# A change to a kernel

A Trainium2 kernel in raw Bass. Each change is traced through the code before it is run; then its result is given, and at the end why.

## The inputs

From the reference program:

~~~python
kernel_name = 'mk_recurrent_d1_jaxref_r8_47ee75'
~~~

The reference program's inputs, by name, type and shape:

~~~text
L0_attn_x: float32 [4, 512, 256]
L0_attn_log_decay: float32 [16]
L0_attn_Wq: float32 [256, 256]
L0_attn_Wk: float32 [256, 256]
L0_attn_Wv: float32 [256, 256]
L0_attn_Wo: float32 [256, 256]
L0_attn_Wg1: float32 [256, 16]
L0_attn_Wg2: float32 [16, 256]
L0_attn_norm_w: float32 [256]
L0_ffn_input2: float32 [256, 256]
L0_ffn_scale: float32 []
L0_ffn_scale1: float32 []
~~~

## The kernel

This version passes the check below. Parts that the changes do not touch are left out, as marked.

~~~python
from contextlib import ExitStack
import concourse.bass as bass
from concourse import mybir
F32 = mybir.dt.float32
F32R = mybir.dt.float32r
BF16 = mybir.dt.bfloat16
I32 = mybir.dt.int32
ALU = mybir.AluOpType
ACT = mybir.ActivationFunctionType
AX_X = mybir.AxisListType.X
P = 128
EPS = 1e-5
def layer_kernel(nc, x, log_decay, Wq, Wk, Wv, Wo, Wg1, Wg2, norm_w, W2, scale, scale1, out):
    B, N, D = x.shape
    H = log_decay.shape[0]
    E = D // H
    NB = N // P
    KH = D // P
    HH = H // KH
    C = P // 2
    GR = Wg1.shape[1]
    S = 2
    T = S * P
    W = KH * T
    PAIRS = B // S
    STEPS = PAIRS * NB
# ... lines 27 to 32 stand in the diff
    with ExitStack() as ctx:
        def sb(name, shape, dt=F32):
            return ctx.enter_context(nc.sbuf_tensor(name, shape, dt))
        def sem(name):
            return ctx.enter_context(nc.semaphore(name))
        x_sb = sb("x_sb", [P, B * NB, D])
        w_f32 = sb("w_f32", [P, 3, KH, D])
        w_hi = sb("w_hi", [P, 3, KH, D], F32R)
        w_lo = sb("w_lo", [P, 3, KH, D], F32R)
        wo_f32 = sb("wo_f32", [P, KH, D])
        wo_scaled = sb("wo_scaled", [P, KH, D])
        wo_hi = sb("wo_hi", [P, KH, D], F32R)
        wo_lo = sb("wo_lo", [P, KH, D], F32R)
# ... lines 46 to 48 left out
        wg1_b = sb("wg1_b", [P, KH, P], F32R)
        wg2_f32 = sb("wg2_f32", [P, D])
        wg2_hi = sb("wg2_hi", [P, D], F32R)
        minus_53 = sb("minus_53", [P, 1])
        minus_third = sb("minus_third", [P, 1])
# ... lines 54 to 60 stand in the diff
        w2_f32 = sb("w2_f32", [P, KH, D])
        w2_y = sb("w2_y", [P, KH, D])
        w2_m = sb("w2_m", [P, KH, D])
        w2_q = sb("w2_q", [P, KH, D], BF16)
        w2_over = sb("w2_over", [P, KH, D], BF16)
        w2_fp8 = sb("w2_fp8", [P, KH, D], BF16)
# ... lines 67 to 92 left out
        head_sum = sb("head_sum", [P, KH, P])
# ... lines 94 to 121 left out
        gate_tanh = sb("gate_tanh", [P, 2, 2, 4 * C])
        ffn_silu = sb("ffn_silu", [P, 3, S * D])
# ... lines 124 to 131 left out
        og = sb("og", [P, 2, 2, 4 * C])
        og_sq = sb("og_sq", [P, 2, 4 * C])
# ... lines 134 to 139 left out
        sg = sb("sg", [P, 2, S * D])
        y = sb("y", [P, 3, S, D])
        b_s = ctx.enter_context(nc.psum_tensor("b_s", [P, 1024], F32))
        b_o = ctx.enter_context(nc.psum_tensor("b_o", [P, 1024], F32))
        b_x = ctx.enter_context(nc.psum_tensor("b_x", [P, 512], F32))
        b_q = ctx.enter_context(nc.psum_tensor("b_q", [P, 512], F32))
        b_kv = ctx.enter_context(nc.psum_tensor("b_kv", [P, 1024], F32))
        b_k = b_kv[:, 0:512]
        b_v = b_kv[:, 512:1024]
        ps_score = [b_s[:, 0:512], b_s[:, 512:1024], b_o[:, 0:512], b_o[:, 512:1024]]
        ps_over = b_s[:, 0:W]
        ps_ffn = b_s[:, 0:512].rearrange("p (s n) -> p s n", s=S)
        ps_gate = b_s[:, 512:1024].rearrange("p (k t) -> p k t", k=KH)
        ps_o = b_o[:].rearrange("p (c z) -> p c z", c=2)[:, :, 0:256]
        ps_xT = b_x[:].rearrange("p (k t) -> p k t", k=KH)
        ps_sum, rs_var, rs_half, rs_err, rs_full, rs_pair = (b_x[:, m * C:m * C + C] for m in range(6))
        ps_rs = b_x[:].rearrange("p (k t) -> p k t", k=KH)
        ps_q = b_q[:].rearrange("p (k t) -> p k t", k=KH)
        ps_out = b_q[:].rearrange("p (s n) -> p s n", s=S)
        ps_ffn0 = b_q[:].rearrange("p (s n) -> p s n", s=S)
        ps_u = [b[:, 0:W // 2].rearrange("p (k s e) -> p k s e", k=KH, s=S) for b in (b_q, b_k)]
        ps_k = b_k[:].rearrange("p (s n) -> p s n", s=S)
        ps_kT = b_k[:].rearrange("p (k t) -> p k t", k=KH)
        ps_k0 = b_v[:].rearrange("p (s n) -> p s n", s=S)
        ps_v = b_v[:].rearrange("p (s n) -> p s n", s=S)
        ps_g1T = b_v[:, 0:T]
        ps_spread = b_v[:, 0:KH * P].rearrange("p (k t) -> p k t", k=KH)
        ps_u_last = b_x[:, W // 2:W].rearrange("p (k s e) -> p k s e", k=KH, s=S)
        ps_o_last = b_kv[:].rearrange("p (c z) -> p c z", c=2)[:, :, 0:256]
# ... lines 169 to 175 stand in the diff
        s_x = [sem(f"x_loaded_{n}") for n in range(4)]
        s_w = [sem(f"w{name}_loaded") for name in "qkv"]
        s_wg1 = sem("wg1_loaded")
        s_wg2 = sem("wg2_loaded")
        s_w2 = sem("w2_loaded")
        s_wo = sem("wo_loaded")
        s_ld = sem("log_decay_loaded")
        s_scale = [sem(f"scale{n}_loaded") for n in range(2)]
# ... lines 184 to 211 left out
        s_y4 = sem("e4_y_ready")
# ... lines 213 to 234 left out
        s_gate = sem("gate_tanh_ready")
        s_ffnps = sem("ffn_in_psum")
        s_ffn = sem("ffn_silu_ready")
        s_score = sem("scores_in_psum")
        s_probs = sem("probs_ready")
# ... lines 240 to 242 left out
        s_mid = sem("state_mid_ready")
        s_end = sem("state_end_ready")
        s_ownmid = sem("own_mid_ready")
        s_ownend = sem("own_end_ready")
        s_owncross = [[sem(f"own_cross_loaded_{p}_{n}") for n in range(2)] for p in range(PAIRS)]
# ... lines 248 to 258 stand in the diff
        s_on = sem("on_ready")
        s_onlast = sem("last_on_halves_ready")
        s_onhi = sem("on_hi_ready")
        s_onlo = sem("on_lo_ready")
        s_outps = sem("out_in_psum")
        s_sg = sem("sg_ready")
# ... lines 265 to 267 left out
        s_y = sem("y_ready")
        s_stored = [sem(f"y_stored_{n}") for n in range(2)]
        def need(eng, s, v):
            if v > 0:
                eng.wait_ge(s, v)
        def known(n):
            return 0 <= n < STEPS
# ... lines 275 to 278 left out
        def x_tiles(n):
            first = S * NB * pair(n) + pos(n)
            return slice(first, first + NB + 1, NB)
# ... lines 282 to 285 left out
        def masks(n):
            return 4 + 3 * n
# ... lines 288 to 291 left out
        def _(sp):
# ... lines 293 to 296 left out
            sp.dma_start(ld_row[:], log_decay.unsqueeze(0).broadcast_to([P, H])).then_inc(s_ld, 16)
            load_w(0, Wq)
            load_w(1, Wk)
            sp.dma_start(scales[:, 0:1], scale.unsqueeze(0).broadcast_to([P, 1])).then_inc(s_scale[0], 16)
# ... lines 301 to 306 left out
            sp.dma_start(scales[:, 1:2], scale1.unsqueeze(0).broadcast_to([P, 1])).then_inc(s_scale[1], 16)
# ... lines 308 to 313 left out
            for kk in range(KH):
                sp.dma_start(nw_col[:, kk:kk + 1], norm_w[kk * P:kk * P + P].unsqueeze(1)).then_inc(s_wo, 16)
# ... lines 316 to 327 left out
            def store(n):
                sp.wait_ge(s_y, n + 1)
# ... lines 330 to 349 left out
        def _(pool):
# ... lines 351 to 398 left out
            def add_x(n):
                pool.wait_ge(s_sg, n + 1)
                need(pool, s_stored[n % 2], 16 * (n // 2))
                g.tensor_tensor(y[:, n % 2], sg[:, n % 2].rearrange("p (s d) -> p s d", s=S), x_sb[:, x_tiles(n), :], ALU.add).then_inc(s_y, 1)
            def mask_copy(n):
                pool.wait_ge(s_copied, n)
                pool.wait_ge(s_ops, n)
                g.tensor_tensor(probs[:, 1], scores_copy[:].rearrange("p (s z) -> p s z", s=S),
                                decay_mask[:, 1].unsqueeze(1).broadcast_to([P, S, 4 * C]), ALU.mult).then_inc(s_poolprobs, 1)
# ... lines 408 to 416 left out
            g.memset(eps_col[:], EPS).then_inc(s_pool, 1)
# ... lines 418 to 423 left out
            g.affine_select(out=own_head[:], in_=ones_row[:], compare_op=ALU.is_ge, fill=0.0, base=0,
                            pattern=[[-E, HH]], channel_multiplier=1).then_inc(s_pool, 1)
            pool.wait_ge(s_pool, 8)
            g.affine_select(out=own_head[:], in_=own_head[:], compare_op=ALU.is_ge, fill=0.0, base=E - 1,
                            pattern=[[E, HH]], channel_multiplier=-1).then_inc(s_pool, 1)
            pool.wait_ge(s_pool, 9)
            g.tensor_scalar(lag[C:P], lag[C:P], float(C), 1.0, ALU.add, ALU.mult).then_inc(s_lag, 1)
            pool.wait_ge(s_lag, 1)
            g.tensor_scalar(pos_col[0:C], pos_col64[0:C], -float(C), 1.0, ALU.add, ALU.mult).then_inc(s_pool, 1)
            pool.wait_ge(s_pool, 10)
            g.tensor_scalar(pos_col[C:P], pos_col64[C:P], 1.0, 0.0, ALU.mult, ALU.add).then_inc(s_pool, 1)
            pool.wait_ge(s_pool, 11)
            g.memset(head_sum[:], 0.0).then_inc(s_pool, 1)
# ... lines 437 to 464 left out
            for n in range(1, STEPS - 1):
# ... lines 466 to 469 left out
                if n > 1:
                    add_x(n - 2)
# ... lines 472 to 476 left out
                own_state_end(n)
                decay_k(n + 1)
                if known(n + 3):
                    norm_factors(n + 3)
# ... lines 481 to 487 stand in the diff
            def normalise(n):
                u = n % 2
                act.wait_ge(s_shift, n + 1)
                need(act, s_xTps, n - 1)
                tiles = x_tiles(n)
                a.activation(xn[:, u, 0], x_sb[:, tiles.start, :], ACT.Identity, bias=shift[:, u, 0:1], scale=rstd[:, u, 0:1])
                a.activation(xn[:, u, 1], x_sb[:, tiles.start + NB, :], ACT.Identity, bias=shift[:, u, 1:2],
                             scale=rstd[:, u, 1:2]).then_inc(s_xn, 1)
            def high_xT(n):
                act.wait_ge(s_xTps, n + 1)
                need(act, s_vps, n - 1)
                a.activation(xT_hi[:, n % 2], ps_xT, ACT.Copy).then_inc(s_xThi, 1)
            def scale_y(n):
                act.wait_ge(s_xTlo, n + 1)
                need(act, s_e4sum, n - 1)
                a.activation(e4_y[:, n % 2].rearrange("p (k t) -> p k t", k=KH), ps_xT, ACT.Copy, scale=scales[:, 0:1]).then_inc(s_y4, 1)
# ... lines 504 to 507 left out
            def silu_q_parity(n):
                need(act, s_score, n - 1)
                for par in range(2):
                    a.activation(q_par[:, n % 2, par], ps_q, ACT.Silu, scale=head_parity[:, par:par + 1]).then_inc(s_qpar, 1)
            def find_over(n):
                act.wait_ge(s_e4q, n + 1)
                act.wait_ge(s_probs, masks(max(n, 1) - 1))
                need(act, s_ffn, n - 1)
                need(act, s_xqT, n)
                a.activation(ps_over, e4_q[:], ACT.Copy, scale=E4_OVER).then_inc(s_over, 1)
# ... lines 518 to 522 left out
            def silu_v(n):
                act.wait_ge(s_vps, n + 1)
                need(act, s_ops, n - 1)
                dst = v_par[:, n % 2].rearrange("p (q c) -> p q c", q=2)[:, :, 0:W].rearrange("p q (a b e) -> p q a b e", a=H, b=2)[:, :, :, 0, :]
                src = b_v[:].rearrange("p (a b e) -> p b a e", a=H, b=2)
                a.activation(dst, src, ACT.Silu).then_inc(s_v, 1)
            def high_g1(n):
                act.wait_ge(s_g1ps, n + 1)
                need(act, s_gateps, n)
                a.activation(g1T[:], ps_g1T, ACT.Copy).then_inc(s_g1hi, 1)
            def gate(n):
                act.wait_ge(s_gateps, n + 1)
                need(act, s_og, n - 1)
                dst = gate_tanh[:, n % 2].rearrange("p c (z t) -> p z c t", z=KH * S)
                src = ps_gate.rearrange("p k (s c t) -> p (k s) c t", s=S, c=2)
                a.activation(dst, src, ACT.Tanh, scale=0.5).then_inc(s_gate, 1)
            def silu_ffn(n):
                act.wait_ge(s_ffnps, 2 - n if n < 2 else n + 1)
                need(act, s_sg, n - 2)
                src = b_q[:] if n == 0 else ps_score[0]
                a.activation(ffn_silu[:, n % 3], src, ACT.Silu, scale=descale[:, 0:1]).then_inc(s_ffn, 1)
            def copy_kT(n):
                act.wait_ge(s_kTps, n + 1)
                need(act, s_score, n - 1)
                a.activation(kT[:, n % 2], ps_kT, ACT.Copy).then_inc(s_kT, 1)
            def copy_scores(n):
                act.wait_ge(s_score, n + 1)
                need(act, s_poolprobs, n - 1)
                a.activation(scores_copy[:], ps_score[1], ACT.Copy).then_inc(s_copied, 1)
            def square_o(n):
# ... lines 553 to 566 stand in the diff
                a.activation(on_hi[:], on[:, n % 2], ACT.Copy).then_inc(s_onhi, 1)
            def high_w(n):
                act.wait_ge(s_w[n], 16)
                a.activation(w_hi[:, n], w_f32[:, n], ACT.Copy).then_inc(s_whi[n], 1)
            act.wait_ge(s_pool, 4)
            a.activation(table_load[:, 0:1], eps_col[:, 0:1], ACT.Exp)
            for u in range(2):
                a.activation(v_par[:, u], eps_col[:, 0:1].broadcast_to([P, 2 * (W + E)]), ACT.Copy, scale=0.0).then_inc(s_vzero, 1)
            act.wait_ge(s_dvec, 1)
            for half in range(KH):
                a.activation(q_decay[:, half], pos_row[:].rearrange("p b c -> p (b c)"), ACT.Exp,
                             scale=ld_col[:, half:half + 1]).then_inc(s_actc, 1)
            a.activation(chunk_decay[:], ld_col[:], ACT.Exp, scale=float(C)).then_inc(s_actc, 1)
            a.activation(k_decay[:], k_logdecay[:], ACT.Exp).then_inc(s_actc, 1)
            act.wait_ge(s_shift, 1)
            a.activation(xn[:, 0, 0], x_sb[:, x_tiles(0).start, :], ACT.Identity, bias=shift[:, 0, 0:1], scale=rstd[:, 0, 0:1]).then_inc(s_xn, 1)
# ... lines 583 to 598 left out
            a.activation(w2_y[:], w2_f32[:], ACT.Copy, scale=scales[:, 1:2]).then_inc(s_w2q, 1)
# ... lines 600 to 605 left out
            a.activation(wg2_hi[:], wg2_f32[:], ACT.Copy).then_inc(s_g2w, 1)
# ... lines 607 to 617 left out
            a.activation(w2_over[:], w2_q[:], ACT.Copy, scale=E4_OVER).then_inc(s_w2q, 1)
# ... lines 619 to 628 left out
            for kk in range(KH):
                a.activation(wo_scaled[:, kk], wo_f32[:, kk], ACT.Copy, scale=nw_col[:, kk:kk + 1]).then_inc(s_woready, 1)
            for n in range(1, STEPS):
                nxt = known(n + 1)
                if known(n + 2):
                    normalise(n + 2)
                copy_scores(n)
                if nxt:
# ... lines 637 to 641 left out
                    if n == 1:
                        for kk in range(KH):
                            a.activation(wo_hi[:, kk], wo_f32[:, kk], ACT.Copy, scale=nw_col[:, kk:kk + 1]).then_inc(s_woready, 1)
# ... lines 645 to 648 left out
                if known(n + 2):
                    high_xT(n + 2)
                    scale_y(n + 2)
                if nxt:
                    copy_kT(n + 1)
                if nxt:
                    silu_ffn(n + 1)
                if n == STEPS - 2:
                    act.wait_ge(s_ffn, STEPS)
# ... lines 658 to 665 stand in the diff
            def stats(n):
                if n > 0:
                    dve.wait_ge(s_x[n] if n < PAIRS else s_x[2 + pair(n)], 16 if n < PAIRS else 32)
                tiles = x_tiles(n)
                for s in range(S):
# ... lines 671 to 682 left out
            def exponent(n):
                dve.wait_ge(s_y4, n + 1)
# ... lines 685 to 689 left out
            def put_nan(n):
                dve.wait_ge(s_over, n + 1)
                need(dve, s_ffnps, n - 1 if n != 2 else 2)
                v.scalar_tensor_tensor(out=xqT[:, n % 2].rearrange("p k t -> p (k t)"), in0=ps_over, scalar=0.0, in1=e4_q[:],
                                       op0=ALU.mult, op1=ALU.add).then_inc(s_xqT, 1)
# ... lines 695 to 697 left out
            def mask(n, r):
                dve.wait_ge(s_score, n + 1)
                need(dve, s_ops, n)
                v.tensor_tensor(probs[:, r], ps_score[r].rearrange("p (s z) -> p s z", s=S),
                                decay_mask[:, r].unsqueeze(1).broadcast_to([P, S, 4 * C]), ALU.mult).then_inc(s_probs, 1)
            def add_state_mid(n):
# ... lines 704 to 707 left out
                if pos(n) == 0:
                    v.tensor_copy(state_mid[:, p], u_ps[0]).then_inc(s_mid, 1)
                else:
                    dve.wait_ge(s_end, ends(n - PAIRS))
                    for half in range(KH):
                        st = v.scalar_tensor_tensor(out=state_mid[:, p, half], in0=state_end[:, p, half], scalar=chunk_decay[:, half:half + 1],
                                                    in1=u_ps[0][:, half], op0=ALU.mult, op1=ALU.add)
                    st.then_inc(s_mid, 1)
            def add_state_end(n):
# ... lines 717 to 719 left out
                dve.wait_ge(s_mid, mids(n))
                need(dve, s_ownend, n - PAIRS + 1)
                for half in range(KH):
                    st = v.scalar_tensor_tensor(out=state_end[:, p, half], in0=state_mid[:, p, half], scalar=chunk_decay[:, half:half + 1],
                                                in1=ps_u[1][:, half], op0=ALU.mult, op1=ALU.add)
                st.then_inc(s_end, 1)
            def gate_o(n):
                dve.wait_ge(s_ops, n + 1)
# ... lines 728 to 735 stand in the diff
                dve.wait_ge(s_rs, RS_STEPS * n + 1)
                v.tensor_scalar(og_rs[:].bitcast(I32), rs_var.bitcast(I32), -0.5, float(0x5F1FFFF9), ALU.mult, ALU.add).then_inc(s_rs, 1)
            def root_step(n):
                dve.wait_ge(s_rs, RS_STEPS * n + 2)
                v.scalar_tensor_tensor(out=rs_half, in0=og_rs[:], scalar=-0.703952253, in1=rs_var, op0=ALU.mult, op1=ALU.mult).then_inc(s_rs, 1)
                dve.wait_ge(s_rs, RS_STEPS * n + 3)
                v.tensor_tensor(rs_err, rs_half, og_rs[:], ALU.mult).then_inc(s_rs, 1)
                dve.wait_ge(s_rs, RS_STEPS * n + 4)
                v.scalar_tensor_tensor(out=og_rs[:], in0=rs_err, scalar=0.703952253 * 2.38924456, in1=og_rs[:],
                                       op0=ALU.add, op1=ALU.mult).then_inc(s_rs, 1)
            def root_cubic(n):
                dve.wait_ge(s_rs, RS_STEPS * n + 5)
                v.tensor_tensor(rs_half, rs_var, og_rs[:], ALU.mult).then_inc(s_rs, 1)
                dve.wait_ge(s_rs, RS_STEPS * n + 6)
                v.tensor_tensor(rs_err, rs_half, og_rs[:], ALU.mult).then_inc(s_rs, 1)
            def root_full(n):
                dve.wait_ge(s_rs, RS_STEPS * n + 8)
                v.scalar_tensor_tensor(out=rs_full, in0=rs_half, scalar=20.0 / 9.0, in1=og_rs[:], op0=ALU.add, op1=ALU.mult).then_inc(s_rs, 1)
            def root_pair(n):
                dve.wait_ge(s_rs, RS_STEPS * n + 9)
                v.tensor_copy(rs_hi[:], rs_full).then_inc(s_rs, 1)
                dve.wait_ge(s_rs, RS_STEPS * n + 10)
                v.scalar_tensor_tensor(out=rs_pair, in0=rs_hi[:].bitcast(F32), scalar=head_parity[:, 1:2], in1=rs_full,
# ... lines 759 to 761 left out
                v.tensor_tensor(rs_spread[:], rs_pair.unsqueeze(1).broadcast_to([P, 4, C]),
                                own_block[:].unsqueeze(2).broadcast_to([P, 4, C]), ALU.mult).then_inc(s_spread, 1)
            def head_norm(n):
                dve.wait_ge(s_rsps, n + 1)
                dve.wait_ge(s_og, n + 1)
# ... lines 767 to 795 stand in the diff
                                ps_rs_last[s].rearrange("p (k c t) -> p k c t", k=KH, c=2), ALU.mult).then_inc(s_onlast, 1)
            def product_last(s):
                n = STEPS - 1
                dve.wait_ge(s_outps, n * S + s + 1)
                dve.wait_ge(s_ffn, n + 1)
                cols = slice(s * D, s * D + D)
                v.tensor_tensor(ps_prod_last[s], ps_last[s], ffn_silu[:, n % 3, cols], ALU.mult).then_inc(s_lastsg, 1)
            def add_x_last(s):
                n = STEPS - 1
                dve.wait_ge(s_lastsg, s + 1)
                v.tensor_tensor(y[:, 2, s], ps_prod_last[s], x_sb[:, x_tiles(n).start + NB * s, :], ALU.add).then_inc(s_lasty, 1)
            def product(n):
# ... lines 808 to 814 stand in the diff
            dve.wait_ge(s_pool, 9)
            v.tensor_reduce(head_parity[:, 0:1], own_head[:].rearrange("p (a b) -> p a b", b=2)[:, :, 0], AX_X, ALU.add).then_inc(s_hpar, 1)
            v.tensor_tensor(own_block[:], own_head[:].rearrange("p (a b) -> p a b", b=2)[:, :, 0],
                            own_head[:].rearrange("p (a b) -> p a b", b=2)[:, :, 1], ALU.add)
            v.tensor_tensor(own_quad[:], own_head[:, 0:4], own_head[:, 4:8], ALU.add)
            dve.wait_ge(s_hpar, 1)
            v.tensor_scalar(head_parity[:, 1:2], head_parity[:, 0:1], -1.0, 1.0, ALU.mult, ALU.add).then_inc(s_hpar, 1)
            stats(0)
            dve.wait_ge(s_mv, 1)
            v.tensor_scalar(var_eps[:], mean_var[:, 0, :, 1], EPS, None, ALU.add).then_inc(s_ve, 1)
# ... lines 825 to 829 left out
            v.tensor_reduce(ld_col[:], ld_own[:], AX_X, ALU.add)
# ... lines 831 to 838 left out
            for half in range(KH):
                hs = v.tensor_scalar(head_sum[:, half].rearrange("p (j z) -> p j z", j=8)[:, :, half * HH:half * HH + HH],
                                     own_head[:].unsqueeze(1).broadcast_to([P, 8, HH]), 0.5, None, ALU.mult)
# ... lines 842 to 845 left out
            v.tensor_scalar(xn[:, 0, 1], x_sb[:, x_tiles(0).start + NB, :], rstd[:, 0, 1:2], shift[:, 0, 1:2], ALU.mult, ALU.add).then_inc(s_xnfirst, 1)
            low_w(0)
            dve.wait_ge(s_dvec, 2)
            v.tensor_tensor(lag_logdecay[:], lag_clamped[:].unsqueeze(1).broadcast_to([P, H, C]),
                            ld_units[:].unsqueeze(2).broadcast_to([P, H, C]), ALU.mult).then_inc(s_laglog, 1)
# ... lines 851 to 855 left out
            v.tensor_tensor(decay_mask[:].rearrange("p r (i c) -> p (r i) c", i=4), lag_decay[:],
                            not_ahead[:].unsqueeze(1).broadcast_to([P, H, C]), ALU.mult).then_inc(s_decay, 1)
# ... lines 858 to 863 left out
            for w in (wg1_a, wg1_b):
                v.tensor_copy(w[:, :, g1_cols].rearrange("p k (r z) -> p k r z", r=3)[:, :, :, 0:GR],
                              wg1_f32[:].unsqueeze(2).broadcast_to([P, KH, 3, GR])).then_inc(s_g1w, 1)
# ... lines 867 to 880 left out
            v.scalar_tensor_tensor(out=wg2_stack[:], in0=wg2_hi[:].bitcast(F32), scalar=minus_third[:, 0:1], in1=wg2_f32[:],
                                   op0=ALU.mult, op1=ALU.add).then_inc(s_g2w, 1)
# ... lines 883 to 887 left out
            v.tensor_tensor(w2_m[:], w2_y[:], w2_f32[:], ALU.add).then_inc(s_w2sum, 1)
# ... lines 889 to 892 left out
            v.scalar_tensor_tensor(out=w2_q[:], in0=w2_f32[:], scalar=-1.0, in1=w2_m[:], op0=ALU.mult, op1=ALU.add).then_inc(s_w2q, 1)
            low_g1(1)
            v.reciprocal(inv_scales[:], scales[:]).then_inc(s_dvec, 1)
# ... lines 896 to 898 left out
            v.scalar_tensor_tensor(out=w2_fp8[:], in0=w2_over[:], scalar=0.0, in1=w2_q[:], op0=ALU.mult, op1=ALU.add).then_inc(s_w2q, 1)
# ... lines 900 to 906 left out
            v.tensor_scalar(own_first[:], own_block[:], head_parity[:, 0:1], None, ALU.mult).then_inc(s_ownfirst, 1)
            exponent(2)
            magic(2)
            for n in range(1, STEPS - 1):
# ... lines 911 to 923 left out
                if known(n + 3):
                    stats(n + 3)
                if known(n + 2):
                    low_xT(n + 2)
                gate_o(n)
                if known(n + 2):
                    exponent(n + 2)
                    magic(n + 2)
                    product(n - 1)
            n = STEPS - 1
# ... lines 934 to 947 stand in the diff
                product_last(s)
                add_x_last(s)
        @block.tensor
        def _(pe):
            t = nc.tensor
            def transpose_x(n):
# ... lines 954 to 956 left out
                if n == 1:
                    pe.wait_ge(s_y4, 1)
                need(pe, s_on, n - 2)
                if n == 2:
                    pe.wait_ge(s_y4, 2)
                for s in range(S):
                    for kk in range(KH):
                        mm = t.transpose(ps_xT[:, kk, s * P:s * P + P], xn[:, n % 2, s, kk * P:kk * P + P], ident[:])
                mm.then_inc(s_xTps, 1)
            def project_q(n):
                u = n % 2
                pe.wait_ge(s_xThi, n + 1)
                need(pe, s_sg, n - 2)
                need(pe, s_q, n)
                if n == 2:
                    pe.wait_ge(s_ffn, 2)
# ... lines 973 to 978 left out
                for half in range(KH):
                    for kk in range(KH):
                        mm = t.matmul(ps_q[:, half], w_hi[:, 0, kk, half * P:half * P + P], xT_lo[:, u, kk],
                                      start=False, stop=(kk == KH - 1), skip_group_check=True)
                mm.then_inc(s_qps, 1)
            def project_nat(n, s, dst, w):
# ... lines 985 to 989 left out
                for kk in range(KH):
                    mm = t.matmul(dst[:, s], xT_lo[:, u, kk, tok], w_hi[:, w, kk], start=False, stop=(kk == KH - 1), skip_group_check=True)
                return mm
            def project_k(n, s):
                if s == 0:
                    need(pe, s_kT, n)
                mm = project_nat(n, s, ps_k if n > 0 else ps_k0, 1)
                if s == S - 1:
                    mm.then_inc(s_kps, 1)
            def project_v(n, s):
                if s == 0 and n > 0:
                    pe.wait_ge(s_g1lo, n + 1 if n > 1 else 1)
                mm = project_nat(n, s, ps_v, 2)
                if s == S - 1:
                    mm.then_inc(s_vps, 1)
            def project_g1(n):
# ... lines 1006 to 1011 left out
                for kk in range(KH):
                    mm = t.matmul(ps_g1T, wg1_b[:, kk], xT_lo[:, u, kk], start=False, stop=(kk == KH - 1))
                mm.then_inc(s_g1ps, 1)
            def gate(n):
                pe.wait_ge(s_g1lo, n + 1)
                if n < 2:
                    pe.wait_ge(s_probs, masks(0))
# ... lines 1019 to 1021 left out
                for half in range(KH):
                    mm = t.matmul(ps_gate[:, half], wg2_stack[:, half * P:half * P + P], g1T[:], start=(half == 0), stop=True, skip_group_check=True)
                mm.then_inc(s_gateps, 1)
            def ffn(n):
# ... lines 1026 to 1033 left out
                dst = ps_ffn0 if n == 0 else ps_ffn
                for s in range(S):
                    for kk in range(KH):
                        mm = t.matmul(dst[:, s], xqT[:, n % 2, kk, s * P:s * P + P], w2_fp8[:, kk],
                                      start=(s == 0 and kk == 0), stop=(kk == KH - 1), skip_group_check=True)
                mm.then_inc(s_ffnps, 1)
            def transpose_k(n):
                pe.wait_ge(s_k, n + 1)
                need(pe, s_end, min(n, STEPS - PAIRS))
                for s in range(S):
                    for kk in range(KH):
                        mm = t.transpose(ps_kT[:, kk, s * P:s * P + P], k_nat[:, s, kk * P:kk * P + P], ident[:])
                mm.then_inc(s_kTps, 1)
            def scores(n):
# ... lines 1048 to 1054 left out
                for s in range(S):
                    for half in range(KH):
                        for c in range(2):
                            for r in range(4):
                                rows = slice(32 * r, 32 * r + 32)
                                tok = slice(s * P + c * C, s * P + c * C + C)
                                cols = slice((s * KH + half) * 2 * C, (s * KH + half + 1) * 2 * C)
                                mm = t.matmul(ps_score[r][c * C:c * C + C, cols], kT[rows, u, half, tok],
                                              q_par[rows, u, :, half, tok], start=True, stop=True, skip_group_check=True)
                mm.then_inc(s_score, 1)
            def state_steps(n):
# ... lines 1066 to 1072 left out
                else:
                    pe.wait_ge(s_on, n - 1)
                u_ps = ps_u if known(n + 1) else [ps_u_last]
                for half in range(KH):
                    for s in range(S):
                        for quad in range(2):
                            for c in range(2 if pos(n) < NB - 1 else 1):
# ... lines 1080 to 1082 left out
                                mm = t.matmul(u_ps[c][C * quad:C * quad + C, half, s], kd[rows, u, s, half * P + C * quad:half * P + C * quad + C],
                                              heads[:, first:first + 2, :, 0:E], start=True, stop=True, skip_group_check=True)
                mm.then_inc(s_u, 1)
            def from_state(n):
                u = n % 2
                last = n == STEPS - 1
                dst = ps_o_last if last else ps_o
# ... lines 1090 to 1096 left out
                for half in range(KH):
                    for s in range(S):
                        z = (half * S + s) * C
                        for c in (1, 0) if pos(n) > 0 else (1,):
                            for quad in range(2):
                                cols = slice(C * quad, C * quad + C)
                                rows = cols if c == 1 else slice(C - C * quad, P - C * quad)
                                st = own_cross[rows, (pos(n) - 1) % 2, pair(n), half, s] if c == 0 else own_mid[rows, u, half, s]
                                qs = qd_cross[rows, u, half, s] if c == 0 else qd[rows, u, half, s * P + C:s * P + P]
                                t.matmul(dst[cols, c, z:z + C], st, qs, start=(last and half == 0 and s == 0), stop=False,
                                         skip_group_check=True)
            def from_chunk(n, half, s):
                u = n % 2
                last = n == STEPS - 1
                dst = ps_o_last if last else ps_o
                if half == 0 and s == 0:
                    pe.wait_ge(s_probs, masks(n))
                    need(pe, s_poolprobs, n)
                    pe.wait_ge(s_v, n + 1)
                for par in range(2):
                    for r in range(4):
                        for c in range(2):
                            rows = slice(c * C, c * C + C)
                            z = (half * S + s) * C
                            i = (half * 2 + par) * C
                            blk = par * W + (s * HH + half * 4 + r) * 2 * E
                            mm = t.matmul(dst[32 * r:32 * r + 32, c, z:z + C], v_par[rows, u, blk:blk + 2 * E],
                                          probs[rows, r, s, i:i + C],
                                          start=(half == 0 and s == 0 and par == 0 and not last),
                                          stop=(par == 1), skip_group_check=True)
                if half == KH - 1 and s == S - 1:
# ... lines 1128 to 1148 stand in the diff
                dst = ps_rs_last2 if n == STEPS - 2 else ps_rs
                for half in range(KH):
                    mm = t.matmul(dst[:, half], head_spread[:, half], rs_spread[:].rearrange("p j t -> p (j t)"),
# ... lines 1152 to 1158 stand in the diff
                mm.then_inc(s_rsps, 1)
            def project_o(n, s):
                if n == STEPS - 1:
                    pe.wait_ge(s_onlast, s + 1)
                elif s == 0:
                    pe.wait_ge(s_on, n + 1)
                    if known(n + 2):
                        pe.wait_ge(s_mid, mids(n + 1))
                        pe.wait_ge(s_end, ends(n + 1))
                    elif n == STEPS - 2:
                        pe.wait_ge(s_probs, masks(STEPS - 1))
                dst = ps_out[:, s] if n < STEPS - 2 else ps_out_last2[:, s] if n < STEPS - 1 else ps_last[s]
                if n < STEPS - 2:
                    tok = slice(s * P, s * P + P)
                    pe.wait_ge(s_onhi, n + 1)
                    pe.wait_ge(s_woready, 4)
                    for kk in range(KH):
                        t.matmul(dst, on_hi[:, kk, tok], wo_hi[:, kk], start=(kk == 0 and s == 0), stop=False, skip_group_check=True)
                    pe.wait_ge(s_wolo, 1)
                    for kk in range(KH):
                        t.matmul(dst, on_hi[:, kk, tok], wo_lo[:, kk], start=False, stop=False, skip_group_check=True)
                    pe.wait_ge(s_onlo, n + 1)
                    for kk in range(KH):
                        mm = t.matmul(dst, on_lo[:, kk, tok], wo_hi[:, kk], start=False, stop=(kk == KH - 1), skip_group_check=True)
                    mm.then_inc(s_outps, 1)
                    return
                for kk in range(KH):
                    mm = t.matmul(dst, on[:, n % 2, kk, s * P:s * P + P], wo_scaled[:, kk], start=(kk == 0 and (s == 0 or n == STEPS - 1)),
                                  stop=(kk == KH - 1), skip_group_check=True)
                mm.then_inc(s_outps, 1)
            def keep_warm(count, dst):
                for _ in range(count):
                    t.matmul(dst[:, 0:P], ident[:], ident[:], start=True, stop=True)
# ... lines 1192 to 1203 left out
            for half in range(KH):
                for kk in range(KH):
                    mm = t.matmul(ps_kT[:, half], w_hi[:, 1, kk, half * P:half * P + P], xT_lo[:, 0, kk],
                                  start=False, stop=(kk == KH - 1), skip_group_check=True)
            mm.then_inc(s_kTps, 1)
# ... lines 1209 to 1239 left out
            for half in range(KH):
                mm = t.transpose(ps_spread[:, half], head_sum[:, half], ident[:])
            mm.then_inc(s_pec, 1)
            for n in range(1, STEPS - 1):
                scores(n)
                head_sums(n - 1)
# ... lines 1246 to 1252 left out
                state_steps(n)
                from_chunk(n, 0, 0)
                gate(n + 1)
                if known(n + 2):
                    transpose_x(n + 2)
# ... lines 1258 to 1264 stand in the diff
                if not known(n + 2):
                    state_steps(n + 1)
                else:
                    project_o(n - 1, 1)
# ... lines 1269 to 1274 stand in the diff
            from_chunk(n, 0, 1)
# ... lines 1276 to 1286 stand in the diff
            for s in range(S):
                project_o(n, s)
_INS = ['L0_attn_x', 'L0_attn_log_decay', 'L0_attn_Wq', 'L0_attn_Wk', 'L0_attn_Wv', 'L0_attn_Wo', 'L0_attn_Wg1',
        'L0_attn_Wg2', 'L0_attn_norm_w', 'L0_ffn_input2', 'L0_ffn_scale', 'L0_ffn_scale1']
_OUTS = [((4, 512, 256), 'float32')]
# ... lines 1292 to 1310 left out
~~~

## The check

Each version is built for the chip and then run in the instruction-level simulator with its race detector on. The run must end, and the outputs must be finite and agree with the reference within bounds. A version can fail by a data race, a semaphore race, a deadlock, NaN or inf, wrong values, a read of memory that it has not written, or a refusal by the build. The simulator fills memory that was never written with NaN and refuses most reads of bytes that still belong to an earlier tile. The race detector takes semaphore waits and drains, with what follows from them, as order. Queue order serves between TensorE's matmuls and transposes, except in the row-tile case below; on another engine it does not order a compute instruction's write after an earlier compute instruction's read, whatever the distance. It also counts as data races, when nothing orders them, two engines on one PSUM bank and 32-partition quadrant, reads included; two matmuls from different row tiles of one tiling mode into one bank and quadrant; and two Pool instructions in which different Q7 cores both read or both write the same 16 partitions, the cores being counted from each operand's start partition. A wait on an engine's compute instruction covers its earlier compute instructions. Most reads of SBUF or PSUM bytes last written under another tensor's name are refused, padding included.

## Change 1, to the kernel above

~~~diff
--- before.py
+++ after.py
@@ -27,6 +27,7 @@
     RS_STEPS = 11
     assert (P, NB, KH, HH, E, GR, PAIRS) == (128, 4, 2, 8, 16, 16, 2)
     ROOT_SCALE = 0.75 ** (2.0 / 3.0)
+    SQ_LAST = 2.0 ** -30
     E4_MIN = 2.0 ** -6
     E4_MAGIC = 1.5 * 2.0 ** 20
     E4_OVER = (2.0 ** 127) / 232.0
@@ -54,7 +55,10 @@
         root_eps = sb("root_eps", [P, 2])
         root_var = sb("root_var", [P, 2, C])
         root_sqrt = sb("root_sqrt", [P, 2, C])
-        root_inv = sb("root_inv", [P, 2, C])
+        root_inv = sb("root_inv", [P, C])
+        root_square = sb("root_square", [P, C])
+        root_num = sb("root_num", [P, C])
+        out_copy = sb("out_copy", [P, S * D])
         own_first = sb("own_first", [P, 4])
         rs_blocks = sb("rs_blocks", [P, 2, 4, C])
         wg2_stack = sb("wg2_stack", [P, D], F32R)
@@ -169,7 +173,7 @@
         ps_out_last2 = b_o[:, 0:512].rearrange("p (s n) -> p s n", s=S)
         ps_rs_last = [b_x[:, 0:T], b_o[:, 512:512 + T]]
         ps_rs_last2 = b_o[:, 512:1024].rearrange("p (k t) -> p k t", k=KH)
-        ps_sum_last = b_s[:, 0:C]
+        ps_sum_last, root_den, root_inv_den, root_y = (b_s[:, m * C:m * C + C] for m in range(4))
         ps_prod_last = [b_kv[:, 0:D], b_kv[:, 512:512 + D]]
         ps_last = [b_s[:, 0:D], b_s[:, 512:512 + D]]
         s_xfirst = [sem(f"first_x_loaded_{s}") for s in range(S)]
@@ -248,11 +252,17 @@
         s_qdcross = [sem(f"qd_cross_loaded_{n}") for n in range(2)]
         s_ops = sem("o_in_psum")
         s_og = sem("og_ready")
+        s_oglast = sem("last_og_halves_ready")
         s_sq = sem("og_sq_ready")
+        s_sqlast = sem("last_og_sq_halves_ready")
         s_sum = sem("head_sums_in_psum")
         s_rs = sem("og_rs_steps")
         s_sqrt = sem("last_square_roots_ready")
         s_lastrs = sem("last_rs_steps")
+        s_rootsq = sem("last_root_square_ready")
+        s_rootnum = sem("last_root_numerator_ready")
+        s_lastspread = sem("last_rs_blocks_ready")
+        s_outcopied = sem("out_of_second_last_step_copied")
         s_ownfirst = sem("own_first_ready")
         s_spread = sem("rs_spread_ready")
         s_rsps = sem("rs_in_psum")
@@ -481,7 +491,17 @@
             own_state_mid(STEPS - 1)
             mask_copy(STEPS - 1)
             add_x(STEPS - 3)
-            add_x(STEPS - 2)
+            pool.wait_ge(s_sqrt, 3)
+            g.tensor_tensor(root_square[:], root_sqrt[:, 1], root_sqrt[:, 1], ALU.mult).then_inc(s_rootsq, 1)
+            pool.wait_ge(s_rootsq, 1)
+            pool.wait_ge(s_sqrt, 4)
+            g.tensor_tensor(root_num[:], root_square[:], root_var[:, 1], ALU.add).then_inc(s_rootnum, 1)
+            n = STEPS - 2
+            pool.wait_ge(s_outcopied, 1)
+            pool.wait_ge(s_ffn, n + 1)
+            pool.wait_ge(s_y, n)
+            g.tensor_tensor(sg[:, n % 2], out_copy[:], ffn_silu[:, n % 3], ALU.mult).then_inc(s_sg, 1)
+            add_x(n)
         @block.scalar
         def _(act):
             a = nc.scalar
@@ -553,14 +573,27 @@
                 act.wait_ge(s_og, n + 1)
                 need(act, s_sum, n)
                 a.activation(og_sq[:], og[:, n % 2], ACT.Square).then_inc(s_sq, 1)
+            def square_o_last(half):
+                n = STEPS - 1
+                act.wait_ge(s_oglast, half + 1)
+                act.wait_ge(s_sum, n)
+                cols = slice(half * P, half * P + P)
+                a.activation(og_sq[:, :, cols], og[:, n % 2, :, cols], ACT.Square, scale=SQ_LAST).then_inc(s_sqlast, 1)
             def square_w(n):
                 act.wait_ge(s_rs, RS_STEPS * n + 7)
                 a.activation(rs_half, rs_err, ACT.Square, bias=minus_53[:, 0:1]).then_inc(s_rs, 1)
             def square_root(n):
                 act.wait_ge(s_sum, n + 1)
-                src = ps_sum if n < STEPS - 1 else ps_sum_last
-                a.activation(root_sqrt[:, n % 2], src, ACT.Sqrt, bias=root_eps[:, 0:1], scale=ROOT_SCALE * 2.0 / E).then_inc(s_sqrt, 1)
-                a.activation(root_var[:, n % 2], src, ACT.Identity, bias=root_eps[:, 1:2], scale=2.0 / E).then_inc(s_sqrt, 1)
+                a.activation(root_sqrt[:, n % 2], ps_sum, ACT.Sqrt, bias=root_eps[:, 0:1], scale=ROOT_SCALE * 2.0 / E).then_inc(s_sqrt, 1)
+                a.activation(root_var[:, n % 2], ps_sum, ACT.Identity, bias=root_eps[:, 1:2], scale=2.0 / E).then_inc(s_sqrt, 1)
+            def square_root_last(n):
+                act.wait_ge(s_sum, n + 1)
+                a.activation(root_sqrt[:, n % 2], ps_sum_last, ACT.Sqrt, bias=root_eps[:, 1:2], scale=2.0 / E / SQ_LAST ** 2).then_inc(s_sqrt, 1)
+                act.wait_ge(s_lastrs, 5)
+                a.activation(root_var[:, n % 2], ps_sum_last, ACT.Identity, bias=root_eps[:, 1:2], scale=2.0 / E / SQ_LAST ** 2).then_inc(s_sqrt, 1)
+            def copy_out(n):
+                act.wait_ge(s_outps, S * (n + 1))
+                a.activation(out_copy[:].rearrange("p (s n) -> p s n", s=S), ps_out_last2, ACT.Copy).then_inc(s_outcopied, 1)
             def high_on(n):
                 act.wait_ge(s_on, n + 1)
                 need(act, s_outps, S * n)
@@ -658,8 +691,12 @@
                     a.activation(table_load[:, 0:1], eps_col[:, 0:1], ACT.Sqrt)
                 if not nxt:
                     square_root(n - 1)
-                square_o(n)
-            square_root(STEPS - 1)
+                if nxt:
+                    square_o(n)
+            for half in range(KH):
+                square_o_last(half)
+            square_root_last(STEPS - 1)
+            copy_out(STEPS - 2)
         @block.vector
         def _(dve):
             v = nc.vector
@@ -728,8 +765,17 @@
                 dve.wait_ge(s_gate, n + 1)
                 need(dve, s_sq, n)
                 need(dve, s_on, n - 1)
-                v.scalar_tensor_tensor(out=og[:, n % 2], in0=gate_tanh[:, n % 2], scalar=1.0, in1=ps_o if n < STEPS - 1 else ps_o_last,
+                v.scalar_tensor_tensor(out=og[:, n % 2], in0=gate_tanh[:, n % 2], scalar=1.0, in1=ps_o,
                                        op0=ALU.add, op1=ALU.mult).then_inc(s_og, 1)
+            def gate_o_last(half):
+                n = STEPS - 1
+                dve.wait_ge(s_ops, n + 1)
+                dve.wait_ge(s_gate, n + 1)
+                dve.wait_ge(s_sq, n)
+                dve.wait_ge(s_on, n - 1)
+                cols = slice(half * P, half * P + P)
+                v.scalar_tensor_tensor(out=og[:, n % 2, :, cols], in0=gate_tanh[:, n % 2, :, cols], scalar=1.0, in1=ps_o_last[:, :, cols],
+                                       op0=ALU.add, op1=ALU.mult).then_inc(s_oglast, 1)
             def root_seed(n):
                 dve.wait_ge(s_sum, n + 1)
                 v.tensor_scalar(rs_var, ps_sum if n < STEPS - 1 else ps_sum_last, 2.0 / E, 4.0 * EPS, ALU.mult, ALU.add).then_inc(s_rs, 1)
@@ -767,29 +813,43 @@
                 need(dve, s_outps, S * (n - 1))
                 v.tensor_tensor(on[:, n % 2].rearrange("p k (s c t) -> p (k s) c t", s=S, c=2), og[:, n % 2].rearrange("p c (z t) -> p z c t", z=KH * S),
                                 (ps_rs_last2 if n == STEPS - 2 else ps_rs).rearrange("p k (s c t) -> p (k s) c t", s=S, c=2), ALU.mult).then_inc(s_on, 1)
-            def root_last(n):
+            def root_second_last(n):
                 u = n % 2
-                k = 4 * (n - (STEPS - 2))
-                dve.wait_ge(s_sqrt, 2 * (n - (STEPS - 2)) + 1)
-                v.reciprocal(root_inv[:, u], root_sqrt[:, u]).then_inc(s_lastrs, 1)
-                dve.wait_ge(s_sqrt, 2 * (n - (STEPS - 2)) + 2)
-                dve.wait_ge(s_lastrs, k + 1)
-                v.tensor_tensor(rs_half, root_var[:, u], root_inv[:, u], ALU.mult).then_inc(s_lastrs, 1)
-                dve.wait_ge(s_lastrs, k + 2)
-                v.tensor_tensor(rs_err, rs_half, root_inv[:, u], ALU.mult).then_inc(s_lastrs, 1)
-                dve.wait_ge(s_lastrs, k + 3)
-                v.scalar_tensor_tensor(out=rs_full, in0=rs_err, scalar=-3.0 / ROOT_SCALE, in1=root_inv[:, u],
+                dve.wait_ge(s_sqrt, 1)
+                v.reciprocal(root_inv[:], root_sqrt[:, u]).then_inc(s_lastrs, 1)
+                dve.wait_ge(s_sqrt, 2)
+                dve.wait_ge(s_lastrs, 1)
+                v.tensor_tensor(rs_half, root_var[:, u], root_inv[:], ALU.mult).then_inc(s_lastrs, 1)
+                dve.wait_ge(s_lastrs, 2)
+                v.tensor_tensor(rs_err, rs_half, root_inv[:], ALU.mult).then_inc(s_lastrs, 1)
+                dve.wait_ge(s_lastrs, 3)
+                v.scalar_tensor_tensor(out=rs_full, in0=rs_err, scalar=-3.0 / ROOT_SCALE, in1=root_inv[:],
                                        op0=ALU.add, op1=ALU.mult).then_inc(s_lastrs, 1)
-            def root_blocks(n):
-                u = n % 2
-                dve.wait_ge(s_lastrs, 4 * (n - (STEPS - 2)) + 4)
+                dve.wait_ge(s_lastrs, 4)
                 dve.wait_ge(s_ownfirst, 1)
                 v.tensor_tensor(rs_blocks[:, u], rs_full.unsqueeze(1).broadcast_to([P, 4, C]),
                                 own_first[:].unsqueeze(2).broadcast_to([P, 4, C]), ALU.mult).then_inc(s_spread, 1)
+            def root_last(n):
+                u = n % 2
+                dve.wait_ge(s_sqrt, 3)
+                v.scalar_tensor_tensor(out=root_den, in0=ps_sum_last, scalar=2.0 * E * EPS * SQ_LAST ** 2, in1=root_sqrt[:, u],
+                                       op0=ALU.add, op1=ALU.mult).then_inc(s_lastrs, 1)
+                dve.wait_ge(s_lastrs, 5)
+                v.reciprocal(root_inv_den, root_den).then_inc(s_lastrs, 1)
+                dve.wait_ge(s_lastrs, 6)
+                dve.wait_ge(s_rootnum, 1)
+                v.scalar_tensor_tensor(out=root_y, in0=root_num[:], scalar=-(2.0 * E / 3.0) * SQ_LAST ** 2, in1=root_inv_den,
+                                       op0=ALU.mult, op1=ALU.mult).then_inc(s_lastrs, 1)
+            def root_blocks_last(s):
+                u = (STEPS - 1) % 2
+                blocks = slice(2 * s, 2 * s + 2)
+                dve.wait_ge(s_lastrs, 7)
+                v.tensor_tensor(rs_blocks[:, u, blocks], root_y.unsqueeze(1).broadcast_to([P, 2, C]),
+                                own_first[:, blocks].unsqueeze(2).broadcast_to([P, 2, C]), ALU.mult).then_inc(s_lastspread, 1)
             def head_norm_last(s):
                 n = STEPS - 1
                 dve.wait_ge(s_rsps, n + s + 1)
-                dve.wait_ge(s_og, n + 1)
+                dve.wait_ge(s_oglast, KH)
                 dve.wait_ge(s_outps, S * (n - 1))
                 v.tensor_tensor(on[:, n % 2].rearrange("p k (s c t) -> p s k c t", s=S, c=2)[:, s],
                                 og[:, n % 2].rearrange("p c (k s t) -> p s k c t", k=KH, s=S)[:, s],
@@ -808,7 +868,7 @@
                 dve.wait_ge(s_outps, S * (n + 1))
                 dve.wait_ge(s_ffn, max(n + 1, 2))
                 need(dve, s_y, n - 1)
-                v.tensor_tensor(sg[:, n % 2], b_q[:] if n < STEPS - 2 else b_o[:, 0:512], ffn_silu[:, n % 3], ALU.mult).then_inc(s_sg, 1)
+                v.tensor_tensor(sg[:, n % 2], b_q[:], ffn_silu[:, n % 3], ALU.mult).then_inc(s_sg, 1)
             def low_w(n):
                 dve.wait_ge(s_whi[n], 1)
                 v.tensor_tensor(w_lo[:, n], w_f32[:, n], w_hi[:, n].bitcast(F32), ALU.subtract).then_inc(s_wlo, 1)
@@ -934,14 +994,14 @@
             add_state_mid(n)
             for r in (2, 3, 0):
                 mask(n, r)
-            root_last(n - 1)
-            root_blocks(n - 1)
-            gate_o(n)
+            root_second_last(n - 1)
             product(n - 2)
+            for half in range(KH):
+                gate_o_last(half)
             head_norm(n - 1)
             root_last(n)
-            root_blocks(n)
-            product(n - 1)
+            for s in range(S):
+                root_blocks_last(s)
             for s in range(S):
                 head_norm_last(s)
             for s in range(S):
@@ -1128,21 +1188,27 @@
                     mm.then_inc(s_ops, 1)
             def head_sums(n):
                 pe.wait_ge(s_sq, n + 1)
-                if n < STEPS - 1:
-                    pe.wait_ge(s_y4, min(n + 3, STEPS))
-                    need(pe, s_on, n)
-                    if n == STEPS - 2:
-                        pe.wait_ge(s_mid, STEPS)
-                else:
-                    pe.wait_ge(s_probs, masks(STEPS - 1))
-                dst = ps_sum if n < STEPS - 1 else ps_sum_last
+                pe.wait_ge(s_y4, min(n + 3, STEPS))
+                need(pe, s_on, n)
+                if n == STEPS - 2:
+                    pe.wait_ge(s_mid, STEPS)
                 for half in range(KH):
                     for s in range(S):
-                        for c in range(2):
-                            j = 2 * s + c
-                            z = (half * S + s) * C
-                            mm = t.matmul(dst[32 * j:32 * j + 32], head_sum[:, half, 0:32], og_sq[:, c, z:z + C],
-                                          start=(half == 0), stop=(half == KH - 1), skip_group_check=True)
+                        mm = sums_of(ps_sum, half, s)
+                mm.then_inc(s_sum, 1)
+            def sums_of(dst, half, s):
+                for c in range(2):
+                    j = 2 * s + c
+                    z = (half * S + s) * C
+                    mm = t.matmul(dst[32 * j:32 * j + 32], head_sum[:, half, 0:32], og_sq[:, c, z:z + C],
+                                  start=(half == 0), stop=(half == KH - 1), skip_group_check=True)
+                return mm
+            def head_sums_last():
+                pe.wait_ge(s_probs, masks(STEPS - 1))
+                for half in range(KH):
+                    pe.wait_ge(s_sqlast, half + 1)
+                    for s in range(S):
+                        mm = sums_of(ps_sum_last, half, s)
                 mm.then_inc(s_sum, 1)
             def spread_rs(n):
                 pe.wait_ge(s_spread, n + 1)
@@ -1152,7 +1218,8 @@
                                   start=(half == 0), stop=True, skip_group_check=True)
                 mm.then_inc(s_rsps, 1)
             def spread_blocks(n, dst, blocks):
-                pe.wait_ge(s_spread, n + 1)
+                if n == STEPS - 2:
+                    pe.wait_ge(s_spread, n + 1)
                 for half in range(KH):
                     mm = t.matmul(dst[:, half], head_spread[:, half].bitcast(F32), rs_blocks[:, n % 2, blocks].rearrange("p j t -> p (j t)"),
                                   start=(half == 0), stop=True, skip_group_check=True)
@@ -1258,7 +1325,8 @@
                 from_chunk(n, 0, 1)
                 from_chunk(n, 1, 0)
                 transpose_k(n + 1)
-                project_o(n - 1, 0)
+                if known(n + 2):
+                    project_o(n - 1, 0)
                 ffn(n + 1)
                 from_state(n)
                 from_chunk(n, 1, 1)
@@ -1269,6 +1337,7 @@
             n = STEPS - 1
             scores(n)
             head_sums(n - 1)
+            project_o(n - 2, 0)
             from_state(n)
             project_o(n - 2, 1)
             from_chunk(n, 0, 0)
@@ -1276,11 +1345,11 @@
             from_chunk(n, 1, 0)
             from_chunk(n, 1, 1)
             spread_blocks(n - 1, ps_rs_last2, slice(0, 4))
-            head_sums(n)
+            head_sums_last()
             project_o(n - 1, 0)
             project_o(n - 1, 1)
-            keep_warm(2, b_k)
             for s in range(S):
+                pe.wait_ge(s_lastspread, s + 1)
                 if s == 1:
                     pe.wait_ge(s_on, n)
                 spread_blocks(n, ps_rs_last[s].rearrange("p (k t) -> p k t", k=KH), slice(2 * s, 2 * s + 2))
~~~

### Trace

1. Hunks in order.
 - Constants: `SQ_LAST = 2**-30` is added.
 - SBUF: `root_inv` shrinks to [P, C]; `root_square`, `root_num` and `out_copy` are new.
 - PSUM names: `root_den`, `root_inv_den` and `root_y` join `ps_sum_last` as four 64-column slices of `b_s`.
 - Semaphores: `s_oglast`, `s_sqlast`, `s_rootsq`, `s_rootnum`, `s_lastspread` and `s_outcopied` are new.
 - Pool tail: a square, a numerator, the product of step 6 and `add_x(6)`.
 - ACT: `square_o_last`, `square_root_last` and `copy_out`.
 - DVE: `gate_o_last`, `root_second_last`, a rewritten `root_last` and `root_blocks_last`; `product(6)` is removed.
 - PE: `sums_of` and `head_sums_last`; `project_o(5, 0)` moves behind `head_sums(6)`; `keep_warm(2, b_k)` is removed; `s_lastspread` waits are added.

2. Sizes. STEPS = 8, C = 64, W = 512. SBUF growth per partition is `root_square` 256 B, `root_num` 256 B and `out_copy` 2048 B, less 256 B from `root_inv`: 2304 B. The total cannot be formed from the printed lines.

3. Does the arithmetic for the last root still give the old value? Let v = var + 4·EPS.
 - The old chain gives r = 1/(0.75^(1/3)·√v), then (v·r² − 3/ROOT_SCALE)·r = −(8/3)/√v.
 - New: the sums carry 2^-60. `root_den` = (E/2)·SQ²·v·s with s ≈ √v. `root_num` = s² + v. `root_y` = −(2E/3)·SQ²·(s²+v)/((E/2)·SQ²·v·s) = −(4/3)·2v/(v·√v) = −(8/3)/√v.
 - A relative error e in s gives 2(1+e) over (1+e) and cancels to first order.
 - At v = 4e-5 the denominator is about 2e-24 and its reciprocal about 6e23, both ordinary fp32. The contents of `root_eps` are written in left-out lines, but column 1 already serves as the v bias in the old `root_var` activation. The values agree.

4. Step-7 og. `gate_o_last` writes `og[:, 1]` in halves. Its earlier readers are `square_o(5)` and `head_norm(5)`. `dve.wait_ge(s_sq, 7)` and `dve.wait_ge(s_on, 6)` cover both. `square_o_last` overwrites `og_sq`, which `head_sums(6)` reads; `act.wait_ge(s_sum, 7)` orders that. `head_sums_last` waits for `s_sqlast` 1, then 2. In each quadrant of `b_s`, half 0 starts the group and half 1 adds to it.

5. Can moving `project_o(5, 0)` make a cycle? It produces `s_outps` 11. `high_on(5)` and `head_norm(6)` need only 10, while `product(5)` needs 12. On DVE, `product(5)` stands behind `root_second_last(6)`, which needs `s_sqrt` 2, hence `s_sum` 7, hence `head_sums(6)`. The PE issues `head_sums(6)` before `project_o(5, 0)`, and its printed waits (`s_sq` 7, `s_y4`, `s_on` 6, `s_mid` 8) do not pass through the moved call. No cycle shows.

6. Pool product of step 6. `copy_out` waits `s_outps` 14 and reads `b_o` bank 0. Pool then reads only SBUF, which respects its lack of PSUM access. `sg[:, 0]` was last read by `add_x(4)`, covered by `pool.wait_ge(s_y, 6)`. `s_sg` now has two incrementing engines, but `s_y` 6 implies `add_x(5)`, which waited for `s_sg` 6. Pool's increment to 7 therefore cannot serve a smaller wait early.

7. Now the four slices of `b_s`. `b_s[:, m*C:m*C+C]` for m = 0..3 covers columns 0 to 255. A bank holds 512 fp32, so `ps_sum_last`, `root_den`, `root_inv_den` and `root_y` all lie in one bank, over all four quadrants. Which ACT and DVE instructions touch it after `s_sum` 8?
 - ACT A1: Sqrt reads `ps_sum_last`, `s_sqrt` → 3.
 - DVE D1: waits `s_sqrt` 3, reads `ps_sum_last`, writes `root_den`, `s_lastrs` → 5.
 - ACT A2: waits `s_lastrs` 5, reads `ps_sum_last`, `s_sqrt` → 4.
 - DVE D2: waits `s_lastrs` 5, `v.reciprocal(root_inv_den, root_den)`, `s_lastrs` → 6.
 - DVE D3: waits `s_lastrs` 6 and `s_rootnum` 1, writes `root_y`.

8. Is each pair ordered? A1 before D1 by `s_sqrt` 3; D1 before A2 by `s_lastrs` 5. A2 before D3 runs through `s_sqrt` 4, Pool's `root_num` and `s_rootnum` 1. For A2 and D2, both are released by the same value, `s_lastrs` 5. D2 has no wait on `s_sqrt` 4 or `s_rootnum`; those results are first demanded at D3. A2 does not wait for `s_lastrs` 6. Neither precedes the other.

9. Do disjoint columns save this pair? The Trainium skill's PSUM page says that two engines on one bank and 32-partition quadrant collide at any address, with ScalarE against VectorE and disjoint columns included. A2 reads columns 0 to 63 while D2 reads 64 to 127 and writes 128 to 191, on all 128 partitions. The check counts this as a data race.

10. Remaining places.
 - `head_norm(6)` reads `b_o` bank 1 while `project_o(6)` and `copy_out` use bank 0.
 - `spread_blocks(7)` for s = 1 writes bank 1 only after `s_on` 7.
 - For s = 0 it writes `b_x` after `s_lastspread` 1, which follows DVE's reads of `rs_full`.
 - `project_o(7, 0)` writes `b_s` bank 0 after `s_onlast` 1, behind DVE's reads of `root_y`.
 - In the second-last root, ACT's two reads of `b_x` precede DVE's first PSUM access there, through `s_sqrt` 2.

11. Weighing. Values, counts and liveness look consistent. The unordered pair A2 and D2 in bank 0 of `b_s` exists on every schedule, since both are released by D1's completion and nothing separates them. The forecast is a PSUM bank conflict between ACT's Identity and DVE's reciprocal.

Verdict before the run: it fails with a data race (chance of passing: 4 in 100).

### Result

The version failed with a data race.

~~~text
PsumBankConflict: PSUM bank conflict (core 0): Activation READ(b_s) and the earlier DVE WRITE(b_s) both use PSUM bank 0, partitions 0-31, and nothing orders them: the earlier instruction is DVE instruction #254 and engine Activation is only synchronized with DVE instructions through #253.
Prior Instruction I-1452 : DVE Reciprocal wait:S[last_rs_steps]>=5 out=[dt.float32@b_s_set+128:[[1024, 128], [1, 64]]] in=[dt.float32@b_s_set+64:[[1024, 128], [1, 64]]]  update:S[last_rs_steps]++1
Current Instruction I-850 : ACT Activation wait:S[last_rs_steps]>=5 out=[dt.float32@root_var_set+64:[[128, 128], [1, 64]]] in=[dt.float32@b_s_set:[[1024, 128], [1, 64]], dt.float32@root_eps_set+1:[[2, 128], [1, 1]], 144115188075855870, 0] func=ActivationFunctionType.Identity  update:S[last_square_roots_ready]++1
~~~

## Trying a fix

Step 8 found this pair: DVE #254 is its D2, the reciprocal writing `b_s` columns 128 to 191, and ACT's Identity is its A2. Both wait only for `s_lastrs` 5, which D1 (#253) gives. D2 must follow A2, so it needs `s_sqrt` 4.

~~~diff
--- before.py
+++ after.py
@@ -836,4 +836,5 @@
                                        op0=ALU.add, op1=ALU.mult).then_inc(s_lastrs, 1)
                 dve.wait_ge(s_lastrs, 5)
+                dve.wait_ge(s_sqrt, 4)
                 v.reciprocal(root_inv_den, root_den).then_inc(s_lastrs, 1)
                 dve.wait_ge(s_lastrs, 6)
~~~

The order becomes D1, A2, D2, D3, so ACT and DVE take turns in bank 0. No cycle arises: A2 needs only `s_lastrs` 5 from D1, and 4 is the final count of `s_sqrt`. Pool's numerator stays free to run beside the reciprocal. No space is added. The remaining risk is a second fault in the moved output path or the left-out lines, which the first message hid. Chance of passing: 88 in 100.

The patched version passed the check.

The run confirms that `dve.wait_ge(s_sqrt, 4)` cures the conflict and that the check finds no second fault; the patched version was not run on a chip. The try's "D2 must follow A2" is too strong: making A2 wait for `s_lastrs` 6 would order the pair as well. The patch gives up the overlap of the Identity with the reciprocal. The pass does not test each hunk alone.

## Why change 1 failed

By the Trainium skill's PSUM page, two engines in one bank and quadrant need an order even at different columns. Before the change the last `v.reciprocal` stayed in SBUF, and DVE's first PSUM step of that root waited for both ACT reads.

A chip is exposed too: the hardware does not arbitrate, overlap raises `PSUM_COLLISION`, and colliding readers mostly get wrong data. One semaphore value releases both instructions, so they can overlap; the failing version was not run on a chip.

The trace in hindsight. The forecast was right. Step 8 decided it: "both are released by the same value, `s_lastrs` 5", with no wait either way, and step 9 added that disjoint columns do not help.

Step 3 leaned on the unprinted contents of `root_eps`, and step 2 could form no total. The patched version keeps the new root arithmetic, `copy_out`, Pool's product and the moved `project_o(n - 2, 0)`, so its pass settles those doubts for the check. The list in step 7 leaves out DVE's later reads of the bank, in `root_blocks_last` and `product_last(0)`; both come after D3, so the verdict does not change.

To carry over. When a change puts scratch values into a PSUM bank that another engine also uses, list every instruction of each engine on that bank and quadrant, reads included, and look for two of different engines that nothing orders, such as two that the same semaphore value releases; separate columns do not order them.
